# A change to a kernel

A Trainium2 kernel in raw Bass. Each change is traced through the code before it is run; then its result is given, and at the end why.

## The inputs

From the reference program:

~~~python
kernel_name = 'mk_flamingo_gated_d2_seqx_r8_8a9a1b'
~~~

The reference program's inputs, by name, type and shape:

~~~text
x: float32 [4, 512, 128]
ctx_1024: float32 [4, 154, 128]
g_xattn: float32 [2]
g_ffn: float32 [2]
L0_xattn_Wq: float32 [128, 128]
L0_xattn_bq: float32 [128]
L0_xattn_Wk: float32 [128, 128]
L0_xattn_bk: float32 [128]
L0_xattn_Wv: float32 [128, 128]
L0_xattn_bv: float32 [128]
L0_ffn_wqkv: float32 [2, 128, 1536]
L0_ffn_q_scale: float32 [2, 64]
L0_ffn_k_scale: float32 [2, 64]
L0_ffn_wo: float32 [2, 512, 128]
L0_ffn_ln_g: float32 [2, 128]
L0_ffn_ln_b: float32 [2, 128]
L0_ffn_w1: float32 [2, 128, 682]
L0_ffn_b1: float32 [2, 682]
L0_ffn_w2: float32 [2, 341, 128]
L0_ffn_b2: float32 [2, 128]
L1_xattn_qkv_w: float32 [384, 128]
L1_xattn_qkv_b: float32 [384]
L1_xattn_sa_out_w: float32 [128, 128]
L1_xattn_sa_out_b: float32 [128]
L1_xattn_in_proj_w: float32 [384, 128]
L1_xattn_in_proj_b: float32 [384]
L1_xattn_mha_out_w: float32 [128, 128]
L1_xattn_mha_out_b: float32 [128]
L1_xattn_lin1_w: float32 [512, 128]
L1_xattn_lin1_b: float32 [512]
L1_xattn_lin2_w: float32 [128, 512]
L1_xattn_lin2_b: float32 [128]
L1_xattn_ln1_g: float32 [128]
L1_xattn_ln1_b: float32 [128]
L1_xattn_ln2_g: float32 [128]
L1_xattn_ln2_b: float32 [128]
L1_xattn_ln3_g: float32 [128]
L1_xattn_ln3_b: float32 [128]
L1_ffn_router_w: float32 [128, 64]
L1_ffn_router_b: float32 [64]
L1_ffn_w1: float32 [64, 128, 32]
L1_ffn_b1: float32 [64, 32]
L1_ffn_w2: float32 [64, 32, 128]
L1_ffn_b2: float32 [64, 128]
L1_ffn_sw1: float32 [2, 128, 256]
L1_ffn_sb1: float32 [2, 256]
L1_ffn_sw2: float32 [2, 256, 128]
L1_ffn_sb2: float32 [2, 128]
~~~

## The kernel

This version passes the check below. Parts that the changes do not touch are left out, as marked.

~~~python
from contextlib import ExitStack
import numpy as np
import concourse.bass as bass
from concourse import mybir
ALU = mybir.AluOpType
ACT = mybir.ActivationFunctionType
AX = mybir.AxisListType
F32 = mybir.dt.float32
BF16 = mybir.dt.bfloat16
BATCH, SEQ, D = 4, 512, 128
P = 128
TILES = SEQ // P
SLOTS = (0, 1)
CTX = 154
CH = CTX // 2
LAYERS, HEADS, DH, WINDOW = 2, 8, 64, 64
INNER = HEADS * DH
KEYS = P + WINDOW
HID = int(D * 4 * 2 / 3)
HID_W = [min(P, HID - m * P) for m in range(-(-HID // P))]
CA_HEADS, CA_DH = 8, 16
FF = 512
EXPERTS, TOPK, EXP_H = 64, 8, 32
ROUTED = EXPERTS * EXP_H // P
SHARED = 4
EPS = 1e-5
MASKED = -1.0e30
LOWEST = -3.0e38
ACT_BANKS, DVE_BANKS = 3, 4
DVE_HEADS = HEADS // 2
LN_XATTN, LN_OUTER, LN_FF, LN_TGT, LN_1, LN_2, LN_3, LN_MOE = 0, 1, (2, 3), 4, 5, 6, 7, 8
CHUNKS = ROUTED + SHARED
PER_STEP = 2
STEPS = 8 + LAYERS * (1 + 2 * TILES + 1 + 2 * TILES + 2 + 5) + 7 + 2 * TILES + 2 + 7 + 4 + (CHUNKS + 2) // PER_STEP + 1
LEAD = 14
TOGETHER = 8
TURNS = [0, 1] * TOGETHER + [0, 0, 1] * LEAD + [0, 1] * (STEPS - TOGETHER - 2 * LEAD) + [1] * LEAD
SM_FIRST = 0
def sm_local(l, t):
    return 1 + TILES * l + t
def sm_cross(t):
    return 1 + TILES * LAYERS + t
def layout(names):
    at, out = 0, {}
    for name, w in names:
        out[name] = (at, w)
        at += w
    return out, at
COLS, N_COLS = layout([
    ("bq", 1), ("bk", 1), ("ln_g", 2), ("ln_b", 2), ("b1a", 6), ("b1g", 6), ("bv_sa", 1),
    ("ln1_g", 1), ("ln1_b", 1), ("ln2_g", 1), ("ln2_b", 1), ("bq_ca", 2), ("bk_ca", 2),
    ("lin1_b", 4), ("moe_b1", ROUTED), ("sb1", SHARED), ("sb2", 2)])
ROWS, N_ROWS = layout([
# ... lines 54 to 66 left out
    scale = np.power(base[None, :], power[:, None]).astype(f)
# ... lines 68 to 71 left out
    shape = (TILES, P, 2, DH)
    return [np.ascontiguousarray(x.astype(f).reshape(shape).transpose(1, 0, 2, 3).reshape(P, -1)) for x in (a, b)]
def band_masks():
    i = np.arange(P)[:, None]
    j = np.arange(KEYS)[None, :] - WINDOW
    band = np.where((j <= i) & (j >= i - WINDOW), 0.0, MASKED)
    first = np.where(j < 0, MASKED, band)
    return np.stack([first, band], 1).reshape(P, 2 * KEYS).astype(np.float32)
def expert_selector():
    sel = np.zeros((EXPERTS, ROUTED, P), np.float32)
    for c in range(ROUTED):
        for j in range(P):
            sel[c * (P // EXP_H) + j // EXP_H, c, j] = 1.0
    return np.concatenate([sel, sel], 0).reshape(2 * EXPERTS, ROUTED * P)
def build(nc, a, out):
    ctx = ExitStack()
    with ctx:
        def sb(name, shape, dt=F32):
            return ctx.enter_context(nc.sbuf_tensor(name, shape, dt))
        def per_slot(name, shape, dt=F32):
            return [sb(f"{name}{u}", shape, dt) for u in SLOTS]
        def sem(name):
            return ctx.enter_context(nc.semaphore(name))
# ... lines 95 to 99 left out
        no_mask = sb("no_mask", [P, CTX])
# ... lines 101 to 142 left out
        qT = per_slot("qT", [P, INNER // P, SEQ])
        kT = per_slot("kT", [P, INNER // P, WINDOW + SEQ])
        kcT = per_slot("kcT", [P, 2, CTX])
        v_loc = per_slot("v_loc", [P, TILES + 1, INNER])
        work = per_slot("work", [P, 3 * 2 * INNER])
        ptb = per_slot("ptb", [P, HEADS, P])
        oT = [h[:].rearrange("p (c q) -> p c q", q=P) for h in hT]
        peak = per_slot("peak", [P, HEADS])
        nbias = per_slot("nbias", [P, HEADS])
        sums = per_slot("sums", [P, HEADS])
        rinv = per_slot("rinv", [P, HEADS])
        sumsq = per_slot("sumsq", [P, TILES, 2 * HEADS])
        rnorm = per_slot("rnorm", [P, TILES, 2 * HEADS])
# ... lines 156 to 161 left out
        prob = [w[:, 0:HEADS * KEYS].rearrange("p (h k) -> p h k", h=HEADS) for w in work]
        pta = [w[:, 1536:2560].rearrange("p (h q) -> p h q", h=HEADS) for w in work]
        v_ctx = [w[0:CH, 2560:3072].rearrange("p (j n) -> p j n", j=2) for w in work]
# ... lines 165 to 167 left out
        def route_view(u, k, n):
            return v_loc[u][:, k, 0:n]
# ... lines 170 to 180 left out
        def flat(t):
            return t[:].rearrange("p t d -> p (t d)")
        def col(name, k=0, n=P):
            at, _ = COLS[name]
            return cols[0:n, at + k:at + k + 1]
        def row(name, k=0, w=D, n=P):
            at, _ = ROWS[name]
            return rows[0:n, at + k * w:at + k * w + w]
        act_psum = [ctx.enter_context(nc.psum_tensor(f"act_psum{i}", [P, 512], F32)) for i in range(ACT_BANKS)]
        dve_psum = [ctx.enter_context(nc.psum_tensor(f"dve_psum{i}", [P, 512], F32)) for i in range(DVE_BANKS)]
        moe_psum = ctx.enter_context(nc.psum_tensor("moe_psum", [P, 512], F32))
# ... lines 192 to 197 left out
        def loop_sem(name):
            s = sem(name)
            loop_sem_numbers.append(s.num)
            return s
        def slot_sems(name):
            return [loop_sem(f"{name}{u}") for u in SLOTS]
        act_filled, act_emptied = loop_sem("act_filled"), loop_sem("act_emptied")
        dve_filled, dve_emptied = loop_sem("dve_filled"), loop_sem("dve_emptied")
# ... lines 206 to 208 left out
        peak_ready, exp_done = slot_sems("peak_ready"), slot_sems("exp_done")
        probs_lo_ready, probs_hi_ready = slot_sems("probs_lo_ready"), slot_sems("probs_hi_ready")
        sq_ready, sumsq_ready, rnorm_ready = slot_sems("sq_ready"), slot_sems("sumsq_ready"), slot_sems("rnorm_ready")
        partner_ready, turned_ready, k_ready = slot_sems("partner_ready"), slot_sems("turned_ready"), slot_sems("k_ready")
        own_ready, rinv_ready = slot_sems("own_ready"), slot_sems("rinv_ready")
# ... lines 214 to 247 left out
            def _(act):
                act.wait_ge(small_loaded, 8 * 16)
                at, _ = ROWS["gates"]
                nc.scalar.activation(gate[:], rows[:, at:at + 4], ACT.Tanh).then_inc(gate_made, 1)
# ... lines 252 to 271 left out
            def _(pool):
                pool.wait_ge(small_loaded, 8 * 16)
                for l in range(LAYERS):
                    for k, name in enumerate(("qs", "ks")):
                        for tab, rot in ((tab_a, rot_a), (tab_b, rot_b)):
                            last = nc.gpsimd.tensor_tensor(
                                tab[:, l, :, k, :], rot[:, :, k, :],
                                row(name, l, DH).unsqueeze(1).to_broadcast([P, TILES, DH]), ALU.mult)
                last.then_inc(pool_setup, 1)
                pool.wait_ge(pool_setup, 1)
        loop_sems = range(min(loop_sem_numbers), max(loop_sem_numbers) + 1)
        def one_pass(i_pass, block):
            act_item, dve_item = {}, {}
            def in_turn(slot_steps):
                steps = [slot_steps(u) for u in SLOTS]
                for u in TURNS:
                    next(steps[u])
                assert all(next(step, "done") == "done" for step in steps)
            @block.tensor
            def _(pe):
                def act_bank(name):
                    n = len(act_item)
                    act_item[name] = n
                    if n >= ACT_BANKS:
                        pe.wait_ge(act_emptied, n - ACT_BANKS + 1)
                    return act_psum[n % ACT_BANKS]
                def dve_bank(name):
                    n = len(dve_item)
                    dve_item[name] = n
                    if n >= DVE_BANKS:
                        pe.wait_ge(dve_emptied, n - DVE_BANKS + 1)
                    return dve_psum[n % DVE_BANKS]
                def transpose_tiles(name, src, u):
                    bank = act_bank(name)
                    for t in range(TILES):
                        last = nc.tensor.transpose(bank[:, t * P:(t + 1) * P], src[u][:, t, :], ident[:])
                    last.then_inc(act_filled, 1)
                def transpose_norm(name, ln, u):
                    pe.wait_ge(ln_done[u], ln + 1)
                    transpose_tiles(name, nrm, u)
                def local_attention_steps(l, u):
                    attn_w = wqkv[:, l, :]
                    def project_qk(t):
                        h = hTs[u][:, WINDOW + t * P:WINDOW + (t + 1) * P]
                        for k in range(2):
                            bank = act_bank(("qk", l, t, u, k))
                            nc.tensor.matmul(bank[:], h, attn_w[:, k * INNER:(k + 1) * INNER], start=True, stop=True)\
                              .then_inc(act_filled, 1)
                    def project_v(j):
                        n = P if j < TILES else WINDOW
                        bank = act_bank(("v_loc", l, j, u))
                        nc.tensor.matmul(bank[0:n, :], hTs[u][:, j * P:j * P + n], attn_w[:, 2 * INNER:3 * INNER],
                                         start=True, stop=True).then_inc(act_filled, 1)
                    def turn(t, u):
                        pe.wait_ge(turned_ready[u], TILES * l + t + 1)
                        bank = act_bank(("qT", l, t, u))
                        for c in range(INNER // P):
                            last = nc.tensor.transpose(bank[:, c * P:(c + 1) * P], turned[u][:, 0, c * P:(c + 1) * P], ident[:])
                        last.then_inc(act_filled, 1)
                        pe.wait_ge(k_ready[u], TILES * l + t + 1)
                        bank = dve_bank(("kT", l, t, u))
                        for c in range(INNER // P):
                            last = nc.tensor.transpose(bank[:, c * P:(c + 1) * P], turned[u][:, 1, c * P:(c + 1) * P], ident[:])
                        last.then_inc(dve_filled, 1)
# ... lines 336 to 348 left out
                    def turn_probs(t, u):
                        for g in range(2):
                            pe.wait_ge((probs_lo_ready, probs_hi_ready)[g][u], sm_local(l, t))
                            bank = dve_bank(("pta", l, t, u, g))
                            for i in range(4):
                                last = nc.tensor.transpose(bank[:, i * P:(i + 1) * P], prob[u][:, 4 * g + i, 0:P], ident[:])
                            last.then_inc(dve_filled, 1)
                            bank = act_bank(("ptb", l, t, u, g))
                            for i in range(4):
                                last = nc.tensor.transpose(bank[0:WINDOW, i * P:(i + 1) * P], prob[u][:, 4 * g + i, P:KEYS], ident[:])
                            last.then_inc(act_filled, 1)
                    def mix_values(t, u):
                        pe.wait_ge(dve_emptied, dve_item["pta", l, t, u, 1] + 1)
                        pe.wait_ge(act_emptied, act_item["ptb", l, t, u, 1] + 1)
                        bank = act_bank(("oT", l, t, u))
                        for h in range(HEADS):
                            f = slice(h * DH, (h + 1) * DH)
                            dst = bank[h % 2 * DH:(h % 2 + 1) * DH, h // 2 * P:(h // 2 + 1) * P]
                            nc.tensor.matmul(dst, v_loc[u][:, t, f], pta[u][:, h, :], start=True, stop=False)
                            last = nc.tensor.matmul(dst, v_loc[u][0:WINDOW, t + 1, f], ptb[u][0:WINDOW, h, :], start=False, stop=True)
                        last.then_inc(act_filled, 1)
                    def project_out(t, u):
                        pe.wait_ge(act_emptied, act_item["oT", l, t, u] + 1)
                        bank = dve_bank(("attn_out", l, t, u))
                        for c in range(INNER // P):
                            last = nc.tensor.matmul(bank[:, 0:D], oT[u][:, c, :], wo[:, l, c, :],
                                                    start=(c == 0), stop=(c == INNER // P - 1))
                        last.then_inc(dve_filled, 1)
                    pe.wait_ge(act_emptied, act_item["hTs", l, u] + 1)
                    for t in range(TILES):
# ... lines 379 to 394 left out
                        if n >= 1:
                            project_out(n - 1, u)
                        if n < TILES:
                            turn_probs(n, u)
                        yield
                def cross_attention_steps(u):
                    def ca_scores(t, u):
                        if t == 0:
                            pe.wait_ge(act_emptied, act_item["q_ca", u, 1] + 1)
                        for j in range(4):
                            bank = dve_bank(("s_ca", t, u, j))
                            for c in range(2):
                                part = slice(32 * j, 32 * j + 32)
                                last = nc.tensor.matmul(bank[:, c * CTX:(c + 1) * CTX], qT[u][part, c, t * P:(t + 1) * P],
                                                        kcT[u][part, c, :], start=True, stop=True)
                            last.then_inc(dve_filled, 1)
                    def ca_turn_probs(t, u):
                        for g in range(2):
                            pe.wait_ge((probs_lo_ready, probs_hi_ready)[g][u], sm_cross(t))
                            for j, bank, filled in ((0, dve_bank(("pta_ca", t, u, g)), dve_filled),
                                                    (1, act_bank(("ptb_ca", t, u, g)), act_filled)):
                                for i in range(4):
                                    last = nc.tensor.transpose(bank[0:CH, i * P:(i + 1) * P],
                                                               prob[u][:, 4 * g + i, j * CH:(j + 1) * CH], ident[:])
                                last.then_inc(filled, 1)
                    def ca_mix(t, u):
                        pe.wait_ge(dve_emptied, dve_item["pta_ca", t, u, 1] + 1)
                        pe.wait_ge(act_emptied, act_item["ptb_ca", t, u, 1] + 1)
                        bank = act_bank(("oT_ca", t, u))
                        for h in range(CA_HEADS):
                            part, c = slice(h % 4 * 32, (h % 4 + 1) * 32), h // 4
                            for j, pt in enumerate((pta, ptb)):
                                last = nc.tensor.matmul(bank[part, c * P:(c + 1) * P], v_ctx[u][:, j, 32 * h:32 * h + 32],
                                                        pt[u][0:CH, h, :], start=(j == 0), stop=(j == 1))
                        last.then_inc(act_filled, 1)
                    def ca_project_out(t, u):
                        pe.wait_ge(act_emptied, act_item["oT_ca", t, u] + 1)
                        bank = dve_bank(("ca_out", t, u))
                        for c in range(2):
                            last = nc.tensor.matmul(bank[:, 0:D], oT[u][:, c, :], w_cao[:, c, :], start=(c == 0), stop=(c == 1))
                        last.then_inc(dve_filled, 1)
                    for n in range(TILES + 1):
                        if n >= 1:
                            ca_mix(n - 1, u)
                        if n < TILES:
                            ca_scores(n, u)
                        yield
                        if n >= 1:
                            ca_project_out(n - 1, u)
                        if n < TILES:
                            ca_turn_probs(n, u)
                        yield
                def expert_hidden(u, c):
                    bank = act_bank(("moe_h", u, c))
                    w = w_m1[:, c * P:(c + 1) * P] if c < ROUTED else w_s1[:, c - ROUTED, :]
                    nc.tensor.matmul(bank[:], w, hT[u][:], start=True, stop=True).then_inc(act_filled, 1)
                    if c < ROUTED:
                        if c == 0:
                            pe.wait_ge(dve_emptied, dve_item["cwT_lo", u] + 1)
                        bank = dve_bank(("moe_w", u, c))
                        nc.tensor.matmul(bank[:], sel[:, c, :], cwT_hm[u], start=True, stop=False)
                        nc.tensor.matmul(bank[:], sel[0:EXPERTS, c, :], cwT_lo[u], start=False, stop=True)\
                          .then_inc(dve_filled, 1)
                def expert_out(u, c):
                    if c < ROUTED:
                        pe.wait_ge(dve_emptied, dve_item["moe_w", u, c] + 1)
                    else:
                        pe.wait_ge(act_emptied, act_item["moe_h", u, c] + 1)
                    if c == 0 and u > 0:
                        pe.wait_ge(moe_emptied, u)
                    w = w_m2[:, c, :] if c < ROUTED else w_s2[:, c - ROUTED, :]
                    nc.tensor.matmul(moe_psum[:], w, weighed[u][:, c % 3, :], start=(c == 0), stop=False)
                def slot_steps(u):
# ... lines 468 to 628 left out
                    for t in range(TILES):
                        last = nc.tensor.transpose(bank[0:EXPERTS, t * P:(t + 1) * P], cw_lo[u][:, t, :], identb[:])
                    last.then_inc(dve_filled, 1)
                    yield
                    for c in range(CHUNKS + 2):
# ... lines 634 to 637 left out
                        if c == CHUNKS + 1:
                            pe.wait_ge(act_emptied, act_item["cwT", u] + 1)
                            nc.tensor.matmul(moe_psum[:], b_m2[:], cwT[u], start=False, stop=True).then_inc(moe_filled, 1)
                        if c % PER_STEP == PER_STEP - 1:
                            yield
                    pe.wait_ge(moe_emptied, u + 1)
                    bank = dve_bank(("moe_out", u))
                    for t in range(TILES):
                        last = nc.tensor.transpose(bank[:, t * P:(t + 1) * P], qT[u][:, 0, t * P:(t + 1) * P], ident[:])
                    last.then_inc(dve_filled, 1)
                    yield
                in_turn(slot_steps)
            @block.scalar
            def _(act):
                taken = [0]
                def filled(name):
                    n = act_item[name]
                    assert n == taken[0], name
                    taken[0] += 1
                    act.wait_ge(act_filled, n + 1)
                    return act_psum[n % ACT_BANKS]
                def copy_bank(name, dst, bias=None, scale=1.0, n=P, w=SEQ):
                    bank = filled(name)
                    if bias is None:
                        nc.scalar.copy(dst, bank[0:n, 0:w]).then_inc(act_emptied, 1)
                    else:
                        nc.scalar.activation(dst, bank[0:n, 0:w], ACT.Identity, bias=bias, scale=scale).then_inc(act_emptied, 1)
                def exponentials(u, number, tiles, width, scale_of):
                    act.wait_ge(peak_ready[u], number + 1)
                    for i in range(tiles):
                        last = nc.scalar.activation(prob[u][:, i, 0:width], prob[u][:, i, 0:width], ACT.Exp,
                                                    bias=nbias[u][:, i:i + 1], scale=scale_of(i), accum_out=sums[u][:, i:i + 1])
                    last.then_inc(exp_done[u], 1)
                def local_attention_steps(l, u):
                    def take_qk(t):
                        if t > 0:
                            act.wait_ge(turned_ready[u], TILES * l + t)
                        for k in range(2):
                            copy_bank(("qk", l, t, u, k), raw[u][:, k, :])
                        act.wait_ge(act_emptied, act_item["qk", l, t, u, 1] + 1)
                        nc.scalar.activation(partner[u], raw[u], ACT.Square).then_inc(sq_ready[u], 1)
                    def take_v(j):
                        n = P if j < TILES else WINDOW
                        copy_bank(("v_loc", l, j, u), v_loc[u][0:n, j, :], n=n)
                    def take_turned(t, u):
                        bank = filled(("qT", l, t, u))
                        nc.scalar.copy(qT[u][:, :, t * P:(t + 1) * P], bank[:].rearrange("p (c q) -> p c q", q=P))\
                          .then_inc(act_emptied, 1)
                    def exp_local(t, u):
                        exponentials(u, sm_local(l, t), HEADS, KEYS, lambda i: rnorm[u][:, t, i:i + 1])
                    def take_ptb(t, u):
                        for g in range(2):
                            copy_bank(("ptb", l, t, u, g), ptb[u][0:WINDOW, 4 * g:4 * g + 4, :].rearrange("p t q -> p (t q)"), n=WINDOW)
                    def take_out(t, u):
                        copy_bank(("oT", l, t, u), hT[u][:])
                    for t in range(TILES):
                        take_qk(t)
                        if t >= 1:
                            take_turned(t - 1, u)
                        yield
                        take_v(t)
                        if t == TILES - 1:
                            take_v(TILES)
                        yield
                    take_turned(TILES - 1, u)
                    yield
                    for n in range(TILES + 1):
                        if n >= 1:
                            take_out(n - 1, u)
                        if n < TILES:
                            exp_local(n, u)
                        yield
                        if n < TILES:
                            take_ptb(n, u)
                        yield
                def cross_attention_steps(u):
                    def ca_exp(t, u):
                        exponentials(u, sm_cross(t), CA_HEADS, CTX, lambda i: CA_DH ** -0.5)
                    def ca_take_ptb(t, u):
                        for g in range(2):
                            copy_bank(("ptb_ca", t, u, g), ptb[u][0:CH, 4 * g:4 * g + 4, :].rearrange("p t q -> p (t q)"), n=CH)
                    def ca_take_out(t, u):
                        copy_bank(("oT_ca", t, u), hT[u][:, 0:2 * P], w=2 * P)
                    for n in range(TILES + 1):
                        if n >= 1:
                            ca_take_out(n - 1, u)
                        if n < TILES:
                            ca_exp(n, u)
                        yield
                        if n < TILES:
                            ca_take_ptb(n, u)
                        yield
                def expert_hidden(u, c):
                    bank = filled(("moe_h", u, c))
                    if c < ROUTED:
                        if c >= 3:
                            act.wait_ge(dve_emptied, dve_item["moe_w", u, c - 3] + 1)
                        dst, bias = hid[u][:, c % 3, :], col("moe_b1", c)
                    else:
                        dst, bias = weighed[u][:, c % 3, :], col("sb1", c - ROUTED)
                    nc.scalar.activation(dst, bank[:], ACT.Silu, bias=bias).then_inc(act_emptied, 1)
                def slot_steps(u):
                    copy_bank(("ctxT", u), ctxT[u][:], w=CTX)
# ... lines 741 to 807 left out
                    for c in range(CHUNKS + 2):
                        if c < CHUNKS:
                            expert_hidden(u, c)
                        if c == CHUNKS + 1:
                            act.wait_ge(moe_filled, u + 1)
                            nc.scalar.activation(qT[u][:, 0, :], moe_psum[:], ACT.Identity, bias=sb2_g[:], scale=gate[:, GF1:GF1 + 1])\
                              .then_inc(moe_emptied, 1)
# ... lines 815 to 820 left out
            def _(dve):
                taken = [0]
                links = [0]
                def filled(name):
                    n = dve_item[name]
                    assert n == taken[0], name
                    taken[0] += 1
                    dve.wait_ge(dve_filled, n + 1)
                    return dve_psum[n % DVE_BANKS]
                def link(ins):
                    links[0] += 1
                    ins.then_inc(dve_chain, 1)
                    dve.wait_ge(dve_chain, links[0])
                def norm_stats(src, u):
                    for t in range(TILES):
                        last = nc.vector.bn_stats(stats[u][:, t, :], src[u][:, t, :])
                    link(last)
                    for t in range(TILES):
                        last = nc.vector.bn_aggr(mv[u][:, t, :], stats[u][:, t, :])
                    last.then_inc(ln_stats[u], 1)
                def norm_apply(ln, src, dst, u):
                    dve.wait_ge(ln_rstd[u], ln + 1)
                    for t in range(TILES):
                        last = nc.vector.tensor_scalar(dst[u][:, t, :], src[u][:, t, :], mv[u][:, t, 0:1], rstd[u][:, t:t + 1],
                                                       ALU.subtract, ALU.mult)
                    last.then_inc(ln_done[u], 1)
                def divide(u, number, width):
                    reciprocal_sums(u, number, HEADS)
                    dve.wait_ge(rinv_ready[u], number + 1)
                    some = prob[u][:, 0:DVE_HEADS, 0:width]
                    nc.vector.tensor_tensor(some, some, rinv[u][:, 0:DVE_HEADS].unsqueeze(2).to_broadcast([P, DVE_HEADS, width]),
                                            ALU.mult).then_inc(probs_lo_ready[u], 1)
                def mask_and_peak(bank, at, width, mask, u, i):
                    return nc.vector.tensor_tensor_reduce(out=prob[u][:, i, 0:width], in0=bank[:, at:at + width], in1=mask,
                                                          scale=1.0, scalar=LOWEST, op0=ALU.add, op1=ALU.max,
                                                          accum_out=peak[u][:, i:i + 1])
                def reciprocal_sums(u, number, n):
                    dve.wait_ge(exp_done[u], number + 1)
                    nc.vector.reciprocal(rinv[u][:, 0:n], sums[u][:, 0:n]).then_inc(rinv_ready[u], 1)
                def local_attention_steps(l, u):
                    def sum_squares(t, u):
                        dve.wait_ge(sq_ready[u], TILES * l + t + 1)
                        nc.vector.tensor_reduce(sumsq[u][:, t, :], partner[u].rearrange("p a (h d) -> p (a h) d", d=DH),
                                                AX.X, ALU.add).then_inc(sumsq_ready[u], 1)
                    def rotate_own(t, u):
                        heads = "p a (h d) -> p a h d"
                        nc.vector.tensor_tensor(turned[u].rearrange(heads, d=DH), raw[u].rearrange(heads, d=DH),
                                                tab_a[:, l, t, :, :].unsqueeze(2).to_broadcast([P, 2, HEADS, DH]), ALU.mult)\
                          .then_inc(own_ready[u], 1)
                    def add_partner(t, u):
                        dve.wait_ge(own_ready[u], TILES * l + t + 1)
                        dve.wait_ge(partner_ready[u], TILES * l + t + 1)
                        halves = "p a (h s d) -> p (a h) s d"
                        own, other = (v.rearrange(halves, s=2, d=DH // 2) for v in (turned[u], partner[u]))
                        nc.vector.tensor_tensor(own, own, other[:, :, ::-1, :], ALU.add).then_inc(turned_ready[u], 1)
                    def take_k(t, u):
                        bank = filled(("kT", l, t, u))
                        nc.vector.tensor_copy(kT[u][:, :, WINDOW + t * P:WINDOW + (t + 1) * P],
                                              bank[:].rearrange("p (c q) -> p c q", q=P)).then_inc(dve_emptied, 1)
                    def take_scores(t, u):
                        mask = masks[:, 0 if t == 0 else 1, :]
                        for g in range(2):
                            for odd in range(2):
                                bank = filled(("s_local", l, t, u, g, odd))
                                for i in range(2):
                                    last = mask_and_peak(bank, i * KEYS, KEYS, mask, u, 2 * (2 * g + i) + odd)
                                last.then_inc(dve_emptied, 1)
                        dve.wait_ge(dve_emptied, dve_item["s_local", l, t, u, 1, 1] + 1)
                        if t == 0:
                            dve.wait_ge(rnorm_ready[u], TILES * (l + 1))
                        nc.vector.scalar_tensor_tensor(out=nbias[u][:], in0=peak[u][:], scalar=-1.0, in1=rnorm[u][:, t, 0:HEADS],
                                                       op0=ALU.mult, op1=ALU.mult).then_inc(peak_ready[u], 1)
                    def take_pta(t, u):
                        for g in range(2):
                            bank = filled(("pta", l, t, u, g))
                            nc.vector.tensor_copy(pta[u][:, 4 * g:4 * g + 4, :].rearrange("p t q -> p (t q)"), bank[:])\
                              .then_inc(dve_emptied, 1)
                    def add_attention(t, u):
                        bank = filled(("attn_out", l, t, u))
                        nc.vector.tensor_tensor(y[u][:, t, :], bank[:, 0:D], y[u][:, t, :], ALU.add).then_inc(dve_emptied, 1)
                    for t in range(TILES):
# ... lines 902 to 913 left out
                            divide(u, sm_local(l, n), KEYS)
                        yield
                        if n >= 1:
                            add_attention(n - 1, u)
                        if n < TILES:
                            take_pta(n, u)
                        yield
                def cross_attention_steps(u):
                    def ca_take_scores(t, u):
                        for j in range(4):
                            bank = filled(("s_ca", t, u, j))
                            for c in range(2):
                                last = mask_and_peak(bank, c * CTX, CTX, no_mask[:], u, 4 * c + j)
                            last.then_inc(dve_emptied, 1)
                        dve.wait_ge(dve_emptied, dve_item["s_ca", t, u, 3] + 1)
                        nc.vector.tensor_scalar(nbias[u][:], peak[u][:], -CA_DH ** -0.5, None, ALU.mult).then_inc(peak_ready[u], 1)
                    def ca_take_pta(t, u):
                        for g in range(2):
                            bank = filled(("pta_ca", t, u, g))
                            nc.vector.tensor_copy(pta[u][0:CH, 4 * g:4 * g + 4, :].rearrange("p t q -> p (t q)"), bank[0:CH, :])\
                              .then_inc(dve_emptied, 1)
                    def ca_add(t, u):
                        if t == 0:
                            dve.wait_ge(res_ready[u], LAYERS + 2)
                        bank = filled(("ca_out", t, u))
                        nc.vector.tensor_tensor(y[u][:, t, :], bank[:, 0:D], res[u][:, t, :], ALU.add).then_inc(dve_emptied, 1)
                    for n in range(TILES + 1):
                        if n < TILES:
                            ca_take_scores(n, u)
                            divide(u, sm_cross(n), CTX)
                        yield
                        if n >= 1:
                            ca_add(n - 1, u)
                        if n < TILES:
                            ca_take_pta(n, u)
                            yield
# ... lines 950 to 967 left out
                def weigh(u, c):
                    bank = filled(("moe_w", u, c))
                    dve.wait_ge(act_emptied, act_item["moe_h", u, c] + 1)
                    nc.vector.tensor_tensor(weighed[u][:, c % 3, :], bank[:], hid[u][:, c % 3, :], ALU.mult).then_inc(dve_emptied, 1)
                def slot_steps(u):
                    dve.wait_ge(x_loaded[u], 16)
# ... lines 974 to 1090 left out
                    nc.vector.tensor_tensor(logit[u], bank[:, 0:TILES * EXPERTS].rearrange("p (t e) -> p t e", t=TILES),
                                            row("router_b", 0, EXPERTS).unsqueeze(1).to_broadcast([P, TILES, EXPERTS]), ALU.add)\
                      .then_inc(dve_emptied, 1)
                    dve.wait_ge(dve_emptied, dve_item["logits", u] + 1)
                    link(nc.vector.tensor_reduce(rsmall[u][:, 0, :], logit[u], AX.X, ALU.max))
                    nc.vector.tensor_tensor(logit[u], logit[u], rsmall[u][:, 0, :].unsqueeze(2).to_broadcast([P, TILES, EXPERTS]),
# ... lines 1097 to 1116 left out
            def _(pool):
                links = [0]
                def link(ins):
                    links[0] += 1
                    ins.then_inc(pool_chain, 1)
                    pool.wait_ge(pool_chain, links[0])
                def norm_rstd(ln, u):
                    pool.wait_ge(ln_stats[u], ln + 1)
                    link(nc.gpsimd.tensor_scalar(rstd[u][:], mv[u][:, :, 1], EPS, None, ALU.add))
                    nc.gpsimd.tensor_tensor(rstd[u][:], rstd[u][:], neg_half[:, 0:TILES], ALU.pow).then_inc(ln_rstd[u], 1)
                def add_bias(u, bias):
                    nc.gpsimd.tensor_tensor(res[u][:], y[u][:], bias.unsqueeze(1).to_broadcast([P, TILES, D]), ALU.add)\
                      .then_inc(res_ready[u], 1)
                def scale_norm(ln, u, gain, bias):
                    pool.wait_ge(ln_done[u], ln + 1)
                    link(nc.gpsimd.tensor_tensor(res[u][:], nrm[u][:], gain.unsqueeze(1).to_broadcast([P, TILES, D]), ALU.mult))
                    nc.gpsimd.tensor_tensor(res[u][:], res[u][:], bias.unsqueeze(1).to_broadcast([P, TILES, D]), ALU.add)\
                      .then_inc(res_ready[u], 1)
                def divide(u, number, width):
                    pool.wait_ge(rinv_ready[u], number + 1)
                    some = prob[u][:, DVE_HEADS:, 0:width]
                    nc.gpsimd.tensor_tensor(some, some, rinv[u][:, DVE_HEADS:].unsqueeze(2)
                                            .to_broadcast([P, HEADS - DVE_HEADS, width]), ALU.mult).then_inc(probs_hi_ready[u], 1)
                def attention_steps(u, numbers, width):
                    for number in numbers:
                        divide(u, number, width)
                        yield
                        yield
                    yield
                def rest_for(steps):
                    for _ in range(steps):
                        yield
                def slot_steps(u):
# ... lines 1150 to 1155 left out
                    for l in range(LAYERS):
                        def partners(t, u):
                            pool.wait_ge(sumsq_ready[u], TILES * l + t + 1)
                            heads = "p a (h d) -> p a h d"
                            nc.gpsimd.tensor_tensor(partner[u].rearrange(heads, d=DH), raw[u].rearrange(heads, d=DH),
                                                    tab_b[:, l, t, :, :].unsqueeze(2).to_broadcast([P, 2, HEADS, DH]), ALU.mult)\
                              .then_inc(partner_ready[u], 1)
                            link(nc.gpsimd.tensor_scalar(rnorm[u][:, t, :], sumsq[u][:, t, :], 1e-24, None, ALU.max))
                            nc.gpsimd.tensor_tensor(rnorm[u][:, t, :], rnorm[u][:, t, :], neg_half[:], ALU.pow).then_inc(rnorm_ready[u], 1)
                        def normalise_k(t, u):
                            pool.wait_ge(turned_ready[u], TILES * l + t + 1)
                            pool.wait_ge(rnorm_ready[u], TILES * l + t + 1)
                            k = turned[u][:, 1, :].rearrange("p (h d) -> p h d", d=DH)
                            nc.gpsimd.tensor_tensor(k, k, rnorm[u][:, t, HEADS:].unsqueeze(2).to_broadcast([P, HEADS, DH]), ALU.mult)\
                              .then_inc(k_ready[u], 1)
# ... lines 1171 to 1178 left out
                        yield
                        pool.wait_ge(dve_emptied, dve_item["attn_out", l, TILES - 1, u] + 1)
                        add_bias(u, row("b2", l))
                        norm_rstd(LN_FF[l], u)
# ... lines 1183 to 1211 left out
            def _(sp):
                def of_slot(dram, u):
                    return dram.rearrange("(i u) n d -> u i n d", u=len(SLOTS))[u][bass.ds(i_pass, 1)]
# ... lines 1215 to 1220 left out
                for l in range(LAYERS):
                    for u in SLOTS:
                        sp.wait_ge(dve_emptied, dve_item["attn_out", l, TILES - 1, u] + 1)
                        sp.dma_start(shifted[u][:, :, 0:half], y[u][:, :, 0:half]).then_inc(shift_done[u], 16)
                        for lo, hi in ((0, 112), (112, P - 1)):
# ... lines 1226 to 1228 left out
                for u in SLOTS:
                    sp.wait_ge(dve_emptied, dve_item["moe_out", u] + 1)
                    sp.dma_start(of_slot(out, u).rearrange("b (t p) d -> p (b t) d", p=P), y[u][:])\
                      .then_inc(x_stored[u], 16)
# ... lines 1233 to 1238 left out
def kernel(**inputs):
# ... lines 1240 to 1245 left out
    def column(*vs):
        out = []
        for v in vs:
            v = v.reshape(-1)
            n = -(-v.size // P) * P
            out.append(_np.concatenate([v, _np.zeros(n - v.size, v.dtype)]).reshape(-1, P).T)
        return _np.concatenate(out, 1)
    def spread(w):
        out = _np.zeros(w.shape[:-1] + (2, 4, 2 * CA_DH), w.dtype)
        out[..., :CA_DH] = w.reshape(w.shape[:-1] + (2, 4, CA_DH))
        return out.reshape(w.shape[:-1] + (2 * P,))
    in_w, in_b = i["L1_xattn_in_proj_w"], i["L1_xattn_in_proj_b"]
    b1 = i["L0_ffn_b1"]
    cols = {
        "bq": [i["L0_xattn_bq"]], "bk": [i["L0_xattn_bk"]], "ln_g": list(i["L0_ffn_ln_g"]), "ln_b": list(i["L0_ffn_ln_b"]),
        "b1a": [b1[l, :HID] for l in range(LAYERS)], "b1g": [b1[l, HID:] for l in range(LAYERS)],
        "bv_sa": [i["L1_xattn_qkv_b"][2 * D:]], "ln1_g": [i["L1_xattn_ln1_g"]], "ln1_b": [i["L1_xattn_ln1_b"]],
        "ln2_g": [i["L1_xattn_ln2_g"]], "ln2_b": [i["L1_xattn_ln2_b"]], "bq_ca": [spread(in_b[:D])],
        "bk_ca": [spread(in_b[D:2 * D])], "lin1_b": [i["L1_xattn_lin1_b"]], "moe_b1": [i["L1_ffn_b1"]],
# ... lines 1265 to 1290 left out
    for name, v in arrays.items():
        v = _np.ascontiguousarray(v)
        fed[f"in_{name}_dram"] = v
        aps[name] = nc.dram_tensor(f"in_{name}_dram", v.shape, _mybir.dt.from_np(v.dtype), kind="ExternalInput").ap()
    out = nc.dram_tensor("out_0_dram", (BATCH, SEQ, D), _mybir.dt.float32, kind="ExternalOutput").ap()
# ... lines 1296 to 1299 left out
~~~

## The check

Each version is built for the chip and then run in the instruction-level simulator with its race detector on. The run must end, and the outputs must be finite and agree with the reference within bounds. A version can fail by a data race, a semaphore race, a deadlock, NaN or inf, wrong values, a read of memory that it has not written, or a refusal by the build. The simulator fills memory that was never written with NaN and refuses most reads of bytes that still belong to an earlier tile. The race detector takes semaphore waits and drains, with what follows from them, as order. Queue order serves between TensorE's matmuls and transposes, except in the row-tile case below; on another engine it does not order a compute instruction's write after an earlier compute instruction's read, whatever the distance. It also counts as data races, when nothing orders them, two engines on one PSUM bank and 32-partition quadrant, reads included; two matmuls from different row tiles of one tiling mode into one bank and quadrant; and two Pool instructions in which different Q7 cores both read or both write the same 16 partitions, the cores being counted from each operand's start partition. A wait on an engine's compute instruction covers its earlier compute instructions. Most reads of SBUF or PSUM bytes last written under another tensor's name are refused, padding included.

## Change 1, to the kernel above

~~~diff
--- before.py
+++ after.py
@@ -27,7 +27,7 @@
 MASKED = -1.0e30
 LOWEST = -3.0e38
 ACT_BANKS, DVE_BANKS = 3, 4
-DVE_HEADS = HEADS // 2
+HALF = HEADS // 2
 LN_XATTN, LN_OUTER, LN_FF, LN_TGT, LN_1, LN_2, LN_3, LN_MOE = 0, 1, (2, 3), 4, 5, 6, 7, 8
 CHUNKS = ROUTED + SHARED
 PER_STEP = 2
@@ -40,6 +40,8 @@
     return 1 + TILES * l + t
 def sm_cross(t):
     return 1 + TILES * LAYERS + t
+def half_done(number, g):
+    return 2 * number + g
 def layout(names):
     at, out = 0, {}
     for name, w in names:
@@ -401,13 +403,14 @@
                     def ca_scores(t, u):
                         if t == 0:
                             pe.wait_ge(act_emptied, act_item["q_ca", u, 1] + 1)
-                        for j in range(4):
-                            bank = dve_bank(("s_ca", t, u, j))
-                            for c in range(2):
-                                part = slice(32 * j, 32 * j + 32)
-                                last = nc.tensor.matmul(bank[:, c * CTX:(c + 1) * CTX], qT[u][part, c, t * P:(t + 1) * P],
-                                                        kcT[u][part, c, :], start=True, stop=True)
-                            last.then_inc(dve_filled, 1)
+                        for c in range(2):
+                            for k in range(2):
+                                bank = dve_bank(("s_ca", t, u, c, k))
+                                for i in range(2):
+                                    part = slice(32 * (2 * k + i), 32 * (2 * k + i) + 32)
+                                    last = nc.tensor.matmul(bank[:, i * CTX:(i + 1) * CTX], qT[u][part, c, t * P:(t + 1) * P],
+                                                            kcT[u][part, c, :], start=True, stop=True)
+                                last.then_inc(dve_filled, 1)
                     def ca_turn_probs(t, u):
                         for g in range(2):
                             pe.wait_ge((probs_lo_ready, probs_hi_ready)[g][u], sm_cross(t))
@@ -668,6 +671,13 @@
                         last = nc.scalar.activation(prob[u][:, i, 0:width], prob[u][:, i, 0:width], ACT.Exp,
                                                     bias=nbias[u][:, i:i + 1], scale=scale_of(i), accum_out=sums[u][:, i:i + 1])
                     last.then_inc(exp_done[u], 1)
+                def exponentials_by_halves(u, number, width, scale_of):
+                    for g in range(2):
+                        act.wait_ge(peak_ready[u], half_done(number, g))
+                        for i in range(HALF * g, HALF * g + HALF):
+                            last = nc.scalar.activation(prob[u][:, i, 0:width], prob[u][:, i, 0:width], ACT.Exp,
+                                                        bias=nbias[u][:, i:i + 1], scale=scale_of(i), accum_out=sums[u][:, i:i + 1])
+                        last.then_inc(exp_done[u], 1)
                 def local_attention_steps(l, u):
                     def take_qk(t):
                         if t > 0:
@@ -684,7 +694,7 @@
                         nc.scalar.copy(qT[u][:, :, t * P:(t + 1) * P], bank[:].rearrange("p (c q) -> p c q", q=P))\
                           .then_inc(act_emptied, 1)
                     def exp_local(t, u):
-                        exponentials(u, sm_local(l, t), HEADS, KEYS, lambda i: rnorm[u][:, t, i:i + 1])
+                        exponentials_by_halves(u, sm_local(l, t), KEYS, lambda i: rnorm[u][:, t, i:i + 1])
                     def take_ptb(t, u):
                         for g in range(2):
                             copy_bank(("ptb", l, t, u, g), ptb[u][0:WINDOW, 4 * g:4 * g + 4, :].rearrange("p t q -> p (t q)"), n=WINDOW)
@@ -712,7 +722,7 @@
                         yield
                 def cross_attention_steps(u):
                     def ca_exp(t, u):
-                        exponentials(u, sm_cross(t), CA_HEADS, CTX, lambda i: CA_DH ** -0.5)
+                        exponentials_by_halves(u, sm_cross(t), CTX, lambda i: CA_DH ** -0.5)
                     def ca_take_ptb(t, u):
                         for g in range(2):
                             copy_bank(("ptb_ca", t, u, g), ptb[u][0:CH, 4 * g:4 * g + 4, :].rearrange("p t q -> p (t q)"), n=CH)
@@ -845,11 +855,14 @@
                                                        ALU.subtract, ALU.mult)
                     last.then_inc(ln_done[u], 1)
                 def divide(u, number, width):
-                    reciprocal_sums(u, number, HEADS)
-                    dve.wait_ge(rinv_ready[u], number + 1)
-                    some = prob[u][:, 0:DVE_HEADS, 0:width]
-                    nc.vector.tensor_tensor(some, some, rinv[u][:, 0:DVE_HEADS].unsqueeze(2).to_broadcast([P, DVE_HEADS, width]),
-                                            ALU.mult).then_inc(probs_lo_ready[u], 1)
+                    for g in range(2):
+                        some = slice(HALF * g, HALF * g + HALF)
+                        dve.wait_ge(exp_done[u], half_done(number, g))
+                        nc.vector.reciprocal(rinv[u][:, some], sums[u][:, some]).then_inc(rinv_ready[u], 1)
+                    dve.wait_ge(rinv_ready[u], half_done(number, 1))
+                    some = prob[u][:, HALF:, 0:width]
+                    nc.vector.tensor_tensor(some, some, rinv[u][:, HALF:].unsqueeze(2).to_broadcast([P, HALF, width]),
+                                            ALU.mult).then_inc(probs_hi_ready[u], 1)
                 def mask_and_peak(bank, at, width, mask, u, i):
                     return nc.vector.tensor_tensor_reduce(out=prob[u][:, i, 0:width], in0=bank[:, at:at + width], in1=mask,
                                                           scale=1.0, scalar=LOWEST, op0=ALU.add, op1=ALU.max,
@@ -885,11 +898,13 @@
                                 for i in range(2):
                                     last = mask_and_peak(bank, i * KEYS, KEYS, mask, u, 2 * (2 * g + i) + odd)
                                 last.then_inc(dve_emptied, 1)
-                        dve.wait_ge(dve_emptied, dve_item["s_local", l, t, u, 1, 1] + 1)
-                        if t == 0:
-                            dve.wait_ge(rnorm_ready[u], TILES * (l + 1))
-                        nc.vector.scalar_tensor_tensor(out=nbias[u][:], in0=peak[u][:], scalar=-1.0, in1=rnorm[u][:, t, 0:HEADS],
-                                                       op0=ALU.mult, op1=ALU.mult).then_inc(peak_ready[u], 1)
+                            dve.wait_ge(dve_emptied, dve_item["s_local", l, t, u, g, 1] + 1)
+                            if t == 0:
+                                dve.wait_ge(rnorm_ready[u], TILES * (l + 1))
+                            some = slice(HALF * g, HALF * g + HALF)
+                            nc.vector.scalar_tensor_tensor(out=nbias[u][:, some], in0=peak[u][:, some], scalar=-1.0,
+                                                           in1=rnorm[u][:, t, some], op0=ALU.mult, op1=ALU.mult)\
+                              .then_inc(peak_ready[u], 1)
                     def take_pta(t, u):
                         for g in range(2):
                             bank = filled(("pta", l, t, u, g))
@@ -920,13 +935,16 @@
                         yield
                 def cross_attention_steps(u):
                     def ca_take_scores(t, u):
-                        for j in range(4):
-                            bank = filled(("s_ca", t, u, j))
-                            for c in range(2):
-                                last = mask_and_peak(bank, c * CTX, CTX, no_mask[:], u, 4 * c + j)
-                            last.then_inc(dve_emptied, 1)
-                        dve.wait_ge(dve_emptied, dve_item["s_ca", t, u, 3] + 1)
-                        nc.vector.tensor_scalar(nbias[u][:], peak[u][:], -CA_DH ** -0.5, None, ALU.mult).then_inc(peak_ready[u], 1)
+                        for c in range(2):
+                            for k in range(2):
+                                bank = filled(("s_ca", t, u, c, k))
+                                for i in range(2):
+                                    last = mask_and_peak(bank, i * CTX, CTX, no_mask[:], u, 4 * c + 2 * k + i)
+                                last.then_inc(dve_emptied, 1)
+                            dve.wait_ge(dve_emptied, dve_item["s_ca", t, u, c, 1] + 1)
+                            some = slice(HALF * c, HALF * c + HALF)
+                            nc.vector.tensor_scalar(nbias[u][:, some], peak[u][:, some], -CA_DH ** -0.5, None, ALU.mult)\
+                              .then_inc(peak_ready[u], 1)
                     def ca_take_pta(t, u):
                         for g in range(2):
                             bank = filled(("pta_ca", t, u, g))
@@ -1133,10 +1151,10 @@
                     nc.gpsimd.tensor_tensor(res[u][:], res[u][:], bias.unsqueeze(1).to_broadcast([P, TILES, D]), ALU.add)\
                       .then_inc(res_ready[u], 1)
                 def divide(u, number, width):
-                    pool.wait_ge(rinv_ready[u], number + 1)
-                    some = prob[u][:, DVE_HEADS:, 0:width]
-                    nc.gpsimd.tensor_tensor(some, some, rinv[u][:, DVE_HEADS:].unsqueeze(2)
-                                            .to_broadcast([P, HEADS - DVE_HEADS, width]), ALU.mult).then_inc(probs_hi_ready[u], 1)
+                    pool.wait_ge(rinv_ready[u], half_done(number, 0))
+                    some = prob[u][:, 0:HALF, 0:width]
+                    nc.gpsimd.tensor_tensor(some, some, rinv[u][:, 0:HALF].unsqueeze(2).to_broadcast([P, HALF, width]), ALU.mult)\
+                      .then_inc(probs_lo_ready[u], 1)
                 def attention_steps(u, numbers, width):
                     for number in numbers:
                         divide(u, number, width)
~~~

### Trace

1. The diff, hunk by hunk.
- Constants: `DVE_HEADS` becomes `HALF` (4). `half_done(number, g)` returns `2 * number + g`.
- `ca_scores` (PE): banks are now named `(c, k)` and hold head groups `2k+i`; touches `qT`, `kcT`, `dve_psum`, `dve_filled`.
- ACT: `exponentials_by_halves` is added and used by `exp_local` and `ca_exp`; touches `prob`, `nbias`, `sums`, `peak_ready`, `exp_done`.
- DVE `divide`: two reciprocals, then the multiply of heads 4..7; touches `rinv`, `sums`, `prob`, `rinv_ready`, `probs_hi_ready`.
- DVE `take_scores` and `ca_take_scores`: `nbias` is written per half; touches `peak`, `rnorm`, `peak_ready`, `dve_emptied`.
- Pool `divide`: now heads 0..3, with `probs_lo_ready`.

2. Counts of `half_done`. `SM_FIRST` is 0 and local numbers start at 1. The old wait for number 1 was `peak_ready >= 2`, with one increment per number, so number 0 supplies one. The callers of number 0 are in lines left out. `exponentials` and `reciprocal_sums` stay as they were, with one increment each. Now number 1 gives totals 2 and 3, matching `half_done(1, 0)` = 2 and `half_done(1, 1)` = 3. Number 5 starts from 9 and gives 10 and 11. The last, `sm_cross(3)` = 12, starts from 23 and gives 24 and 25. The same arithmetic holds for `exp_done` (ACT only) and `rinv_ready` (DVE only). Each semaphore has a single incrementing engine, and each target is one definite increment.

3. `probs_lo_ready` and `probs_hi_ready`. PE waits for `sm_local(l, t)` or `sm_cross(t)`, that is 1..12. Each semaphore still rises once per number, lo now from Pool and hi from DVE. PE with g=0 reads heads 0..3, which Pool divided, and with g=1 heads 4..7, which DVE divided. The pairing is right.

4. Local scores, t=0. For g=0 the heads written are `2 * (2 * g + i) + odd`: 0, 2, then 1, 3. That fills columns 0..3 of `peak`. The wait on `("s_local", l, t, u, 0, 1)` covers both banks of that half. The g=1 group fills 4..7 in the same way. Can g=1's writes to `peak` overtake the `nbias` read of g=0? Columns 4..7 and 0..3 are disjoint bytes. ACT exponentiates heads 0..3 while DVE writes heads 4..7 of `prob`, also disjoint.

5. The `rnorm_ready` wait moves ahead of the g=1 banks. Could that close a cycle? Pool produces rnorm from `sumsq_ready`, which does not depend on the g=1 score banks. Its increments belong to the preceding rotation phase, and the exact surrounding PE lines are left out. Nothing printed makes Pool wait for the g=1 half before that rnorm.

6. Reuse from tile to tile. `nbias` 0..3 of the next tile is written after DVE waited `exp_done` for both halves in `divide`. `peak` is rewritten after the chain nbias op, `peak_ready`, ACT, `exp_done`, DVE. `sums` 0..3 is rewritten by ACT after `peak_ready` of the next number, an increment by a DVE instruction later than the reciprocal. `rinv` 0..3, read by Pool, is rewritten after DVE's `take_pta`: Pool's `probs_lo_ready` orders PE's transposes, whose `dve_filled` DVE awaited. `rinv` 4..7, read by DVE itself, returns through `probs_hi_ready`, PE and `dve_filled`. All of these are closed by waits.

7. Divide within one number. Pool starts at `half_done(number, 0)`, raised after `exp_done` half 0, so heads 0..3 are complete. DVE's second reciprocal then writes `rinv` 4..7, outside Pool's read. DVE's multiply waits `rinv_ready` at `half_done(number, 1)`, behind `exp_done` half 1. All operands are SBUF fp32 and legal for Pool and DVE.

8. Cross-attention scores on DVE. Bank `(c, k)` with slice i gives head `4 * c + 2 * k + i`: for c=0 heads 0,1 then 2,3; for c=1 heads 4,5 then 6,7. PE uses part `32 * (2k + i)` and block c for the same head. The old code's head was `4 * c + j` at part `32 * j`, block c, so the mapping agrees. Order of names on both sides is (0,0), (0,1), (1,0), (1,1), so `filled`'s assert holds. Two slices use 2·154·4 = 1232 bytes of the 2048-byte bank.

9. Cross-attention scores on PE, first trip: t=0, c=0, k=0. One bank is taken by `dve_bank(("s_ca", t, u, c, k))`. For i=0 `part` is partitions 0..31 of `qT` and `kcT`; the output is `bank[:, 0:154]`, all 128 partitions. For i=1 `part` is 32..63; the output is `bank[:, 154:308]`, again all 128 partitions of the same bank. Are these in different row tiles? The Trainium skill, in its TensorE page's section on packing small matmuls, takes the row tile from where `lhsT`/`rhs` start in SBUF: row 0 and row 32. Both have K=32 and M=128, so one tiling mode.

10. Does anything order the two? The inner loop is two consecutive `nc.tensor.matmul` calls with no wait; `then_inc(dve_filled, 1)` comes only after the second. Disjoint columns do not help. The Trainium skill's PSUM page states that two TensorE writes from different row tiles of one tiling mode into one bank and quadrant collide and raise an error at 4 or more columns; here there are 154. The check likewise excepts row tiles from TensorE queue order.

11. The replaced code for comparison: a bank belonged to one j, and its two matmuls (c=0, c=1) both read `part = slice(32 * j, 32 * j + 32)`, one row tile. Different j went to different banks. The change mixes rows 0 and 32 (k=0) or 64 and 96 (k=1) in each bank. On the last trip (c=1, k=1) rows 64 and 96 share a bank again, so every cross-score bank has the conflict.

12. Other PE writers nearby: `ca_mix` reads operands from partition 0 for all heads and varies only the output's column tile. The transposes of probabilities start at partition 0. The change adds no conflict there.

13. Weighing. The halved counts, the swap of Pool and DVE, and buffer reuse all close. The remaining fault is step 9's pair, reached at the first cross-attention tile and present on every schedule, since no wait stands between the two matmuls. The values written would be the right ones in disjoint columns, so the forecast is a reported race on a PSUM bank, not wrong numbers.

Verdict before the run: it fails with a data race (chance of passing: 3 in 100).

### Result

The version failed with a data race.

~~~text
PsumBankConflict: PSUM bank conflict (core 0): PE WRITE(dve_psum1) and the earlier PE WRITE(dve_psum1) both use PSUM bank 4, partitions 0-31, and nothing orders them: the earlier instruction is PE instruction #1030 and engine PE is only synchronized with PE instructions through #1009. PSUM collision: two Tensor Engine matmuls from different row tiles (stationary operands at SBUF partitions 0 and 32, tiling mode 32x128) write the same PSUM bank quadrant (partitions 0-127 and 0-127) without ordering. The PE array runs different row tiles of one tiling mode concurrently; on trn2 this is NRT error 1004 (PSUM_COLLISION) at 4 or more fp32 columns per matmul and silently wrong sums at 1-2 columns.
Prior Instruction I-1642 :  PE Matmult wait:S[dve_emptied]>=154 out=[dt.float32@dve_psum1_set:[[512, 128], [1, 154]]] in=[dt.float32@kcT0_set:[[308, 32], [1, 154]], dt.float32@qT0_set:[[2048, 32], [1, 128]]] start_tensor_calc=True stop_tensor_calc=True tile_size=(32, 128) tile_position=(0, 0) 
Current Instruction I-1643 :  PE Matmult out=[dt.float32@dve_psum1_set+154:[[512, 128], [1, 154]]] in=[dt.float32@kcT0_set+9856:[[308, 32], [1, 154]], dt.float32@qT0_set+65536:[[2048, 32], [1, 128]]] start_tensor_calc=True stop_tensor_calc=True tile_size=(32, 128) tile_position=(32, 0)  update:S[dve_filled]++1
~~~

## Trying a fix

Steps 9 and 10 found this: I-1642 and I-1643 are the `i` pair at rows 0 and 32 in `dve_psum1`, bank 4. The repair here gives each bank one row tile `j`, so halves must split heads by `j`, stored at position `2 * j + c`.

~~~diff
--- before.py
+++ after.py
@@ -404,12 +404,11 @@
                         if t == 0:
                             pe.wait_ge(act_emptied, act_item["q_ca", u, 1] + 1)
-                        for c in range(2):
-                            for k in range(2):
-                                bank = dve_bank(("s_ca", t, u, c, k))
-                                for i in range(2):
-                                    part = slice(32 * (2 * k + i), 32 * (2 * k + i) + 32)
-                                    last = nc.tensor.matmul(bank[:, i * CTX:(i + 1) * CTX], qT[u][part, c, t * P:(t + 1) * P],
-                                                            kcT[u][part, c, :], start=True, stop=True)
-                                last.then_inc(dve_filled, 1)
+                        for j in range(4):
+                            bank = dve_bank(("s_ca", t, u, j))
+                            for c in range(2):
+                                part = slice(32 * j, 32 * j + 32)
+                                last = nc.tensor.matmul(bank[:, c * CTX:(c + 1) * CTX], qT[u][part, c, t * P:(t + 1) * P],
+                                                        kcT[u][part, c, :], start=True, stop=True)
+                            last.then_inc(dve_filled, 1)
                     def ca_turn_probs(t, u):
                         for g in range(2):
@@ -429,5 +428,5 @@
                             for j, pt in enumerate((pta, ptb)):
                                 last = nc.tensor.matmul(bank[part, c * P:(c + 1) * P], v_ctx[u][:, j, 32 * h:32 * h + 32],
-                                                        pt[u][0:CH, h, :], start=(j == 0), stop=(j == 1))
+                                                        pt[u][0:CH, 2 * (h % 4) + c, :], start=(j == 0), stop=(j == 1))
                         last.then_inc(act_filled, 1)
                     def ca_project_out(t, u):
@@ -936,12 +935,12 @@
                 def cross_attention_steps(u):
                     def ca_take_scores(t, u):
-                        for c in range(2):
-                            for k in range(2):
-                                bank = filled(("s_ca", t, u, c, k))
-                                for i in range(2):
-                                    last = mask_and_peak(bank, i * CTX, CTX, no_mask[:], u, 4 * c + 2 * k + i)
+                        for g in range(2):
+                            for j in range(2 * g, 2 * g + 2):
+                                bank = filled(("s_ca", t, u, j))
+                                for c in range(2):
+                                    last = mask_and_peak(bank, c * CTX, CTX, no_mask[:], u, 2 * j + c)
                                 last.then_inc(dve_emptied, 1)
-                            dve.wait_ge(dve_emptied, dve_item["s_ca", t, u, c, 1] + 1)
-                            some = slice(HALF * c, HALF * c + HALF)
+                            dve.wait_ge(dve_emptied, dve_item["s_ca", t, u, 2 * g + 1] + 1)
+                            some = slice(HALF * g, HALF * g + HALF)
                             nc.vector.tensor_scalar(nbias[u][:, some], peak[u][:, some], -CA_DH ** -0.5, None, ALU.mult)\
                               .then_inc(peak_ready[u], 1)
~~~

Both matmuls of a bank now start at partition `32 * j`, one row tile, and queue order serves. Four banks per tile and every count stay as they were. The new risk is the head permutation: softmax works position by position, and `ca_mix` reads position `2 * (h % 4) + c` while `v_ctx` and the output keep head `h`. A hidden fault in later cross tiles or left-out waits remains possible but less likely than a pass. Chance of passing: 88 in 100.

The patched version passed the check.

The pass confirms that one row tile per bank, with the head positions remapped, closes the race; the patched version was not run on a chip. The patch cures the fault and adds no wait. The per-half softmax and the swap of DVE and Pool stay. It gives up the change's `(c, k)` banks, so the cross-attention halves now split heads by `j`, not `c`. The three hunks were run only together. The split by `j` is one choice and not a must, as the try had it: one bank for each pair of `c` and `j` would also hold a single row tile and keep the halves split by `c`, with eight banks per tile in place of four. That form was not run.

## Why change 1 failed

The Trainium skill's PSUM page gives the rule: two TensorE writes from different row tiles of one tiling mode into one bank and quadrant can collide, and software has to order them. The check does not take TensorE queue order as that order. Before the change, a bank's two matmuls shared one `part`, hence one row tile, so queue order served. A chip would be harmed: that page measured error 1004 at widths far below `CTX`. The failing version was not run on a chip.

The trace in hindsight. The forecast was right, and steps 9 and 10 decided it. Step 5 rests partly on left-out lines for the rotation phase, and step 2 on unseen callers for number 0. The failing run stopped at cross-attention, so it does not by itself settle every later wait. The patched version keeps the halved counts and the DVE and Pool swap and passes, which supports steps 2 to 7 in the simulator. The head mapping of step 8 belongs to the failing version; the patched version stores heads in another order.

To carry over. When a change regroups which small-K matmuls share a PSUM bank, list the start partition of each operand per bank: different row tiles of one tiling mode writing one bank and quadrant need an order beyond the TensorE queue, even at disjoint columns.
